# A change to a kernel

A Trainium2 kernel in raw Bass. Each change is traced through the code before it is run; then its result is given, and at the end why.

## The inputs

From the reference program:

~~~python
kernel_name = 'mk_decoder_postln_d1_seqx_r4_6a3bc6'
~~~

The reference program's inputs, by name, type and shape:

~~~text
x: float32 [64, 128, 256]
ctx_1024: float32 [64, 128, 256]
L0_attn_Wq: float32 [256, 256]
L0_attn_Wk: float32 [256, 256]
L0_attn_Wv: float32 [256, 256]
L0_attn_Wf: float32 [256, 256]
L0_attn_bf: float32 [256]
L0_attn_Wg: float32 [256, 256]
L0_attn_Wout: float32 [256, 256]
L0_attn_gamma: float32 [256]
L0_attn_beta: float32 [256]
L0_xattn_Wq: float32 [256, 256]
L0_xattn_bq: float32 [256]
L0_xattn_Wk: float32 [256, 256]
L0_xattn_bk: float32 [256]
L0_xattn_Wv: float32 [256, 256]
L0_xattn_bv: float32 [256]
L0_xattn_Wo: float32 [256, 256]
L0_xattn_bo: float32 [256]
L0_ffn_w_gate: float32 [768, 256]
L0_ffn_w_up: float32 [768, 256]
L0_ffn_w_down: float32 [256, 768]
~~~

## The kernel

This version passes the check below. Parts that the changes do not touch are left out, as marked.

~~~python
from contextlib import ExitStack
import concourse.bass as bass
from concourse import mybir
ALU = mybir.AluOpType
ACT = mybir.ActivationFunctionType
AX = mybir.AxisListType
F32 = mybir.dt.float32
# ... lines 8 to 13 stand in the diff
H, HD = 16, 16
KC = D // P
HALF = 2
HH = H // HALF
FF = 768
FC = FF // P
QBLOCK = 32
EPS = 1e-5
MAGIC = 12582912.0
MAGIC16 = 192.0
QMAX = 32767.0
TINY = 1e-12
SIG_TOP = 65535.0 / 65536.0
class Chain:
    def __init__(self, eng, sem, start=0):
        self.eng, self.sem, self.start, self.n = eng, sem, start, 0
    def did(self, ins):
        ins.then_inc(self.sem, 1)
        self.n += 1
    def wait(self):
        self.eng.wait_ge(self.sem, self.start + self.n)
    def wait_apart(self, seen):
        self.wait()
        self.eng.sem_inc(seen, 1)
# ... lines 38 to 40 left out
def setup_block(nc, t, w):
    with ExitStack() as ctx:
        def sb(name, shape, dt=F32):
            return ctx.enter_context(nc.sbuf_tensor(name, shape, dt))
        def sem(name):
            return ctx.enter_context(nc.semaphore(name))
# ... lines 47 to 61 left out
        loaded = sem("setup_loaded")
# ... lines 63 to 65 left out
        turned = sem("setup_turned")
        taken = sem("setup_taken")
        row_made = sem("setup_row_made")
        NT = 16 // 4 + 2 * FC * KC // 4 + KC * FC // 4
        with nc.Block() as block:
# ... lines 71 to 91 left out
            def _(pool):
                nc.gpsimd.memset(t["ident"][:], 0.0).then_inc(ident_set, 1)
                pool.wait_ge(ident_set, 1)
                nc.gpsimd.affine_select(out=t["ident"][:], in_=t["ident"][:], compare_op=ALU.not_equal, fill=1.0,
                                        base=0, pattern=[[-1, P]], channel_multiplier=1).then_inc(ident_set, 1)
            @block.vector
            def _(dve):
# ... lines 99 to 118 left out
                for raw_, s_, r_, ci, nch in ((rawf, su, ru, cu, 2 * FC), (rawd, sd, rd, cd, KC)):
                    flat = raw_.rearrange("p a c d -> p (a c d)") if raw_ is rawf else raw_.rearrange("p c d -> p (c d)")
                    blocks = flat.rearrange("p (n q) -> p n q", q=QBLOCK)
                    nb = blocks.shape[1]
# ... lines 123 to 127 left out
                    top = t["top_u"] if raw_ is rawf else cdm
# ... lines 129 to 146 left out
                for i in range(4):
                    src = bank()
                    V.tensor_copy(t["w_x"][:, i].rearrange("p k o -> p (k o)"), src[:]).then_inc(taken, 1)
                for hi, lo in ([(t["w_uh"], t["w_ul"])] * (2 * FC * KC // 4) + [(t["w_dh"], t["w_dl"])] * (KC * FC // 4)):
                    src = bank()
# ... lines 152 to 161 left out
                V.tensor_copy(t["top_d"][:], tps[1][:, 0:D]).then_inc(taken, 1)
            @block.tensor
            def _(pe):
                T = nc.tensor
# ... lines 166 to 190 left out
def recurrence_block(nc, t, x_d, o_d):
    T = 8
# ... lines 193 to 198 left out
    IJ = HD * HD
    KEPT = HH - 1
    with ExitStack() as ctx:
        def sb(name, shape, dt=F32):
            return ctx.enter_context(nc.sbuf_tensor(name, shape, dt))
        def sem(name):
            return ctx.enter_context(nc.semaphore(name))
# ... lines 206 to 209 left out
        last = sb("rec_last", [P, IJ * (T + 1)])
# ... lines 211 to 226 left out
        stored = [sem(f"stored{i}") for i in range(2)]
        zeroed = sem("rec_zeroed")
        CR = 2
# ... lines 230 to 244 left out
        with nc.Block() as block:
            @block.sync
            def _(sp):
                for u in range(2):
                    sp.sem_inc(stored[u], 32)
                def load(pair, slot):
                    for k in range(2):
                        sp.dma_start(xin[k * B:(k + 1) * B, slot, :], x_d[:, bass.ds(pair * 2 + k, 1), :]
                                     .rearrange("b a d -> b (a d)")).then_inc(x_loaded[slot], 16)
# ... lines 254 to 402 left out
def attention_block(nc, t, x_d, ctx_d, o_d):
    NP = B // 2
    CR = 2
    NV, NG = 4, 2
    with ExitStack() as ctx:
        def sb(name, shape, dt=F32):
            return ctx.enter_context(nc.sbuf_tensor(name, shape, dt))
        def sem(name):
            return ctx.enter_context(nc.semaphore(name))
        def bank(name):
            return ctx.enter_context(nc.psum_tensor(name, [P, 512], F32))
# ... lines 414 to 466 left out
        with nc.Block() as block:
            @block.sync
            def _(sp):
                def load(pair, slot):
                    rows = bass.ds(2 * pair, 2)
                    for dst, src in ((xs, x_d), (cs, ctx_d), (os_, o_d)):
                        sp.dma_start(dst[:, slot], src[rows].rearrange("b t d -> t b d")).then_inc(a_loaded[slot], 16)
# ... lines 474 to 480 left out
            def _(pe):
                T = nc.tensor
# ... lines 483 to 511 left out
                def shift(n):
                    pe.wait_ge(q["m_ready"], n + 1)
                    wait_if(pe, q["mt_ready"], n)
                    T.transpose(F2H, t["mparts"].rearrange("p a h -> p (a h)"), t["ident_b"][:]).then_inc(q["mt_made"], 1)
# ... lines 516 to 601 left out
            def _(act):
                A = nc.scalar
# ... lines 604 to 617 left out
                def step(p, s, before, front, attn):
# ... lines 619 to 624 left out
                    if attn:
                        act.wait_ge(q["q_flat"], 2 * p)
                        for kc in range(KC):
                            for v in range(NV + NG, HH):
                                A.activation(qm[:, 1 - s, kc, :, v], qT[:, kc].rearrange("p (b n) -> p b n", b=2), ACT.Copy,
                                             scale=t["own"][:, v:v + 1]).then_inc(q["q_maska"], 1)
                    if front:
# ... lines 632 to 635 left out
                        for kc in range(KC):
                            A.activation(ogb[:, kc], F0[:, kc * 2 * P:(kc + 1) * 2 * P], ACT.Identity,
                                         bias=t["beta"][:, kc:kc + 1], scale=t["gamma"][:, kc:kc + 1]).then_inc(q["ogb_ready"], 1)
                    if attn:
                        shift_out(n0)
                    if front:
                        act.wait_ge(q["k_made"], p + 1)
                        for kc in range(KC):
                            A.activation(kT[:, s, kc], F1[:, kc * 2 * P:(kc + 1) * 2 * P], ACT.Identity,
                                         bias=t["bk"][:, kc:kc + 1]).then_inc(q["k_ready"], 1)
# ... lines 646 to 655 left out
                    if front:
# ... lines 657 to 659 left out
                        for kc in range(KC):
                            A.activation(qT[:, kc], F1[:, kc * 2 * P:(kc + 1) * 2 * P], ACT.Identity,
                                         bias=t["bq"][:, kc:kc + 1], scale=1.0 / HD ** 0.5).then_inc(q["q_flat"], 1)
                steps(act, step)
            @block.vector
            def _(dve):
# ... lines 666 to 668 left out
                KF, KA = 5, 6
                def maxima(n, c):
                    for g in range(4):
                        dve.wait_ge(q["s_made"], 4 * n + g + 1)
                        V.tensor_reduce(mneg[:, 4 * g:4 * g + 4], SB[g % 2].rearrange("p (h k) -> p h k", h=4),
                                        AX.X, ALU.max, negate=True).then_inc(q["s_taken"], 1)
                    dve.wait_ge(q["s_taken"], CR + 4 * n + 4)
                    c.did(V.tensor_copy(t["mparts"][:, 0], mneg[:]))
                    c.wait()
                    V.tensor_tensor(t["mparts"][:, 1], mneg[:], t["mparts"][:, 0], ALU.subtract).then_inc(q["m_ready"], 1)
# ... lines 679 to 684 left out
                def residual(n, s, b):
                    dve.wait_ge(q["wo_made"], n + 1)
                    V.tensor_tensor(res2[:], BA[:, 0:D], x1b[:, s, b], ALU.add).then_inc(q["res2_ready"], 1)
                def finish(n, c):
# ... lines 689 to 695 left out
                    x2 = t["x2"][:, bass.ds(n, 1), :].rearrange("p a d -> p (a d)")
# ... lines 697 to 715 left out
                def step(p, s, before, front, attn):
                    n0, so = 2 * p - 2, 1 - s
                    cf = Chain(dve, q["a_front"], KF * p)
# ... lines 719 to 742 left out
                    if front:
                        dve.wait_ge(q["wout_made"], p + 1)
                        V.tensor_tensor(res1.rearrange("p b d -> p (b d)"), xs[:, s].rearrange("p b d -> p (b d)"),
                                        F1[:], ALU.add).then_inc(q["res1_ready"], 1)
# ... lines 747 to 753 left out
                    if front:
                        dve.wait_ge(q["q_flat"], 2 * p + 2)
                        for kc in range(KC):
                            for v in range(NV):
                                V.tensor_scalar(qm[:, s, kc, :, v], qT[:, kc].rearrange("p (b n) -> p b n", b=2),
                                                t["own"][:, v:v + 1], None, ALU.mult).then_inc(q["q_maskv"], 1)
# ... lines 760 to 766 left out
            def _(pool):
                G = nc.gpsimd
                def power(var, v, mv, rs, rstd):
                    pool.wait_ge(var, v)
                    G.tensor_tensor(rs, mv, t["half_pow"][:, 0:rs.shape[1]], ALU.pow).then_inc(rstd, 1)
                def step(p, s, before, front, attn):
                    n0 = 2 * p - 2
                    if has_next(p, front):
                        power(q["var_o"], p + 2, mv_o[:, :, 1], rs_o[:], q["rstd_o"])
                    if front:
                        power(q["var_1"], p + 1, mv_1[:, :, 1], rs_1[:], q["rstd_1"])
                        pool.wait_ge(q["x1_ready"], 2 * p + 2)
                        G.tensor_tensor(x1b[:, s], x1[:], t["bo"][:].unsqueeze(1).to_broadcast([P, 2, D]),
                                        ALU.add).then_inc(q["x1b_ready"], 1)
                    if attn:
                        power(q["var_2"], n0 + 1, mv_2[:, 1:2], rs_2[:], q["rstd_2"])
                    if front:
                        pool.wait_ge(q["q_flat"], 2 * p + 2)
                        pool.sem_inc(q["masks_seen"], 1)
                        for kc in range(KC):
                            for v in range(NV, NV + NG):
                                G.tensor_scalar(qm[:, s, kc, :, v], qT[:, kc].rearrange("p (b n) -> p b n", b=2),
                                                t["own"][:, v:v + 1], 0.0, ALU.mult, ALU.add).then_inc(q["q_maskg"], 1)
                    if attn:
                        power(q["var_2"], n0 + 2, mv_2[:, 1:2], rs_2[:], q["rstd_2"])
                power(q["var_o"], 1, mv_o[:, :, 1], rs_o[:], q["rstd_o"])
                steps(pool, step)
def feedforward_block(nc, t, g_d, u_d, out_d):
# ... lines 795 to 810 stand in the diff
        sc = sb("ff_scales", [P, 16])
        cf = sb("ff_coef", [P, 2 * FC])
        early = ExitStack()
        xq = early.enter_context(nc.sbuf_tensor("ff_xq", [P, NT, 2, KC, TOK], F16))
        S_X, R_X, S_U, S_G, R_U, R_G, S_2, R_2, K_2, S_UO, R_O, K_O = range(12)
        def one(i):
            return sc[:, i:i + 1]
        banks = [ctx.enter_context(nc.psum_tensor(f"ff_bank{i}", [P, 512], F32)) for i in range(6)]
        turnb = [ctx.enter_context(nc.psum_tensor(f"ff_turn{i}", [P, 1024], F16)) for i in range(2)]
        def weights(part, kc, a, c):
            return t[part][:, ((kc * 2 + a) * FC + c) * P:((kc * 2 + a) * FC + c + 1) * P]
        def chunk_products(T, bank_, a, c, tile, done):
            terms = [(wp, xp, kc) for kc in range(KC) for wp, xp in (("w_uh", 0), ("w_uh", 1), ("w_ul", 0))]
            for i, (wp, xp, kc) in enumerate(terms):
# ... lines 825 to 838 stand in the diff
                    V = nc.vector
                    v = Chain(dve, q["vchain"])
                    v.did(V.tensor_reduce(top1[:, 0:1], t["x2_top"][:], AX.X, ALU.max))
                    v.wait()
                    dve.sem_inc(q["part"], 1)
                    dve.wait_ge(q["all"], 1)
                    v.did(V.tensor_scalar(one(S_X), topa[:, 0:1], 1.0 / QMAX, TINY, ALU.mult, ALU.max))
                    v.wait()
# ... lines 847 to 879 stand in the diff
                    v.wait()
                    v.did(V.tensor_reduce(top1[:], topr.rearrange("p (a c) -> p a c", a=2), AX.X, ALU.max))
                    v.wait()
                    dve.sem_inc(q["part"], 1)
                    dve.wait_ge(q["all"], 2)
                    v.did(V.tensor_scalar(topa[:], topa[:], one(S_X), 1.0 / QMAX, ALU.mult, ALU.mult))
                    v.wait()
                    v.did(V.tensor_scalar(sc[:, S_U:S_G + 1], topa[:], TINY, None, ALU.max))
                    v.wait()
                    v.did(V.reciprocal(sc[:, R_U:R_G + 1], sc[:, S_U:S_G + 1]))
                    v.wait()
# ... lines 891 to 893 left out
                    v.wait()
                @block.gpsimd
                def _(pool):
                    pool.wait_ge(q["part"], 1)
                    nc.gpsimd.partition_all_reduce(topa[:, 0:1], top1[:, 0:1], P, RMAX).then_inc(q["all"], 1)
                    pool.wait_ge(q["part"], 2)
                    nc.gpsimd.partition_all_reduce(topa[:], top1[:], P, RMAX).then_inc(q["all"], 1)
                @block.tensor
                def _(pe):
# ... lines 903 to 909 stand in the diff
                                for b in range(BT):
                                    m = T.transpose(turnb[part][:, (kc * BT + b) * P:(kc * BT + b + 1) * P],
                                                    src[:, s, b * D + kc * P:b * D + (kc + 1) * P], t["ident_h"][:])
                            m.then_inc(q["turned"], 1)
                    def products(n):
                        pe.wait_ge(q["kept"], 2 + 2 * n + 2)
                        tile = xq[:, bass.ds(n, 1)].rearrange("p a h k n -> p (a h) k n")
                        for k in range(2 * FC):
                            pe.wait_ge(q["maxed"], n * 2 * FC + k + 1)
                            chunk_products(T, banks[k % 6], k // FC, k % FC, tile, q["made"])
                    turn(0, 0)
                    with pe.Fori(0, NT // 2 - 1) as j:
                        for u in range(2):
                            turn(2 * j + u + 1, (u + 1) % 2)
                            products(2 * j + u)
                    turn(NT - 1, 1)
                    products(NT - 2)
# ... lines 927 to 953 stand in the diff
                        with pe.Fori(0, NT) as n:
                            tile = xq[:, bass.ds(n, 1)].rearrange("p a h k n -> p (a h) k n")
                            for c in range(FC):
                                pe.wait_ge(q["rounded"], n * FC + c + 1)
                                chunk_products(nc.tensor, banks[c], a, c, tile, q["made"])
# ... lines 959 to 1060 stand in the diff
                            v.wait()
                            v.did(V.tensor_scalar(topa[:, 1:2], topa[:, 0:1], one(K_O), 1.0 / QMAX, ALU.mult, ALU.mult))
                            v.wait()
                            v.did(V.tensor_scalar(one(S_UO), topa[:, 1:2], TINY, None, ALU.max))
                            v.wait()
                            v.did(V.reciprocal(one(R_O), one(S_UO)))
# ... lines 1067 to 1094 stand in the diff
        early.close()
# ... lines 1096 to 1116 stand in the diff
                    for s in range(2):
                        sp.sem_inc(stored[s], 16)
                    def load(n, s):
                        sp.dma_start(pin[:, s], u_d[bass.ds(n, 1)].rearrange("a p n -> (a p) n")).then_inc(loaded[s], 16)
                    def store(n, s):
                        sp.wait_ge(q["outs"], BT + BT * (n + 1))
                        sp.dma_start(out_d[bass.ds(n * BT, BT)].rearrange("b t d -> t b d"), ob[:, s]).then_inc(stored[s], 16)
# ... lines 1124 to 1134 stand in the diff
                        store(n, n % 2)
                    for s in range(2):
                        sp.wait_ge(stored[s], 16 + 8 * NT)
# ... lines 1138 to 1153 stand in the diff
                    pe.sem_inc(q["made"], 4)
                    with pe.Fori(0, NT // 2) as j:
                        for u in range(2):
                            n = 2 * j + u
                            pe.wait_ge(q["low"], 4 + 2 * n + 2)
                            for b in range(BT):
                                bank_ = banks[2 * u + b // 2][:, b % 2 * D:(b % 2 + 1) * D]
                                if b % 2 == 0:
                                    pe.wait_ge(q["scaled"], 2 * n + b // 2 + 1)
                                i = 0
                                for c in range(FC):
                                    at = slice(c * TOK + b * S, c * TOK + (b + 1) * S)
                                    for xp, wp in ((hi, "w_dh"), (hi, "w_dl"), (lo, "w_dh")):
                                        m = T.matmul(bank_, xp[:, u, at], t[wp][:, c * D:(c + 1) * D],
                                                     start=(i == 0), stop=(i == 3 * FC - 1))
                                        i += 1
                                if b % 2 == 1:
                                    m.then_inc(q["made"], 1)
# ... lines 1172 to 1215 stand in the diff
                        for b in range(BT):
                            c.did(V.bn_aggr(mv[:, s, b], st[:, s, b]))
# ... lines 1218 to 1245 stand in the diff
            return ctx.enter_context(nc.sbuf_tensor(name, shape, dt))
        NT = B * S // 512
        stats_seen = ctx.enter_context(nc.semaphore("stats_seen"))
        o_d = nc.dram_tensor("rec_scratch", (B, S, D), F32).ap()
        g_d = nc.dram_tensor("gate_scratch", (NT, P, FC * 512), F32).ap()
        u_d = nc.dram_tensor("product_scratch", (NT, P, FC * 512), F32).ap()
        t = {
            "ident": sb("ident", [P, P]), "ident_b": sb("ident_b", [P, P], BF16), "ident_h": sb("ident_h", [P, P], F16),
# ... lines 1254 to 1257 left out
            "x2": sb("x2", [P, B, D]), "x2_top": sb("x2_top", [P, B]),
        }
        with ExitStack() as early:
            def se(name, shape, dt=F32):
                return early.enter_context(nc.sbuf_tensor(name, shape, dt))
# ... lines 1263 to 1299 left out
~~~

## The check

Each version is built for the chip and then run in the instruction-level simulator with its race detector on. The run must end, and the outputs must be finite and agree with the reference within bounds. A version can fail by a data race, a semaphore race, a deadlock, NaN or inf, wrong values, a read of memory that it has not written, or a refusal by the build. The simulator fills memory that was never written with NaN and refuses most reads of bytes that still belong to an earlier tile. The race detector takes semaphore waits and drains, with what follows from them, as order. Queue order serves between TensorE's matmuls and transposes, except in the row-tile case below; on another engine it does not order a compute instruction's write after an earlier compute instruction's read, whatever the distance. It also counts as data races, when nothing orders them, two engines on one PSUM bank and 32-partition quadrant, reads included; two matmuls from different row tiles of one tiling mode into one bank and quadrant; and two Pool instructions in which different Q7 cores both read or both write the same 16 partitions, the cores being counted from each operand's start partition. A wait on an engine's compute instruction covers its earlier compute instructions. Most reads of SBUF or PSUM bytes last written under another tensor's name are refused, padding included.

## Change 1, to the kernel above

~~~diff
--- before.py
+++ after.py
@@ -8,6 +8,7 @@
 F16 = mybir.dt.float16
 BF16 = mybir.dt.bfloat16
 I16 = mybir.dt.int16
+U16 = mybir.dt.uint16
 RMAX = bass.bass_isa.ReduceOp.max
 P = 128
 B, S, D = 64, 128, 256
@@ -795,16 +796,17 @@
     TOK = 512
     NT = B * S // TOK
     BT = TOK // S
-    CR = 2
-    NS = 4
     HC = FC // 2
-    U = 4
+    NG = 2 * NT
+    W = HC * TOK
+    I_MULT = 65536.0
     with ExitStack() as ctx:
         def sb(name, shape, dt=F32):
             return ctx.enter_context(nc.sbuf_tensor(name, shape, dt))
         def sem(name):
             return ctx.enter_context(nc.semaphore(name))
         top = sb("ff_top", [P, 2 * FC, NT])
+        topg = sb("ff_topg", [P, NG])
         topr = sb("ff_topr", [P, 2 * FC])
         top1 = sb("ff_top1", [P, 2])
         topa = sb("ff_topa", [P, 2])
@@ -825,14 +827,12 @@
                 m = T.matmul(bank_[:], weights(wp, kc, a, c), tile[:, xp, kc],
                              start=(i == 0), stop=(i == len(terms) - 1))
             m.then_inc(done, 1)
-        def low16(ap):
-            return ap.bitcast(I16).rearrange("p (n two) -> p n two", two=2)[:, :, 0]
         with ExitStack() as c1:
-            xr = c1.enter_context(nc.sbuf_tensor("s1_round", [P, 2, BT * D], F32))
+            xi = c1.enter_context(nc.sbuf_tensor("s1_whole", [P, 2, BT * D], I16))
             xh = c1.enter_context(nc.sbuf_tensor("s1_high", [P, 2, BT * D], F16))
             xl = c1.enter_context(nc.sbuf_tensor("s1_low", [P, 2, BT * D], F16))
             q = {n: c1.enter_context(nc.semaphore("s1_" + n)) for n in
-                 "part all vchain split turned kept made maxed".split()}
+                 "part all vchain whole high low turned kept made maxed".split()}
             with nc.Block() as block:
                 @block.vector
                 def _(dve):
@@ -847,33 +847,32 @@
                     v.did(V.reciprocal(one(R_X), one(S_X)))
                     v.wait()
                     dve.sem_inc(q["maxed"], 6)
-                    BASE = 3
-                    def split(n, s, base):
-                        w = Chain(dve, q["vchain"], base)
+                    def whole(n, s):
+                        V.tensor_scalar(xi[:, s], t["x2"][:, bass.ds(n * BT, BT), :].rearrange("p b d -> p (b d)"),
+                                        one(R_X), None, ALU.mult).then_inc(q["whole"], 1)
+                    def low(n, s):
+                        dve.wait_ge(q["high"], n + 1)
                         dve.wait_ge(q["turned"], 2 * n + 2)
-                        w.did(V.tensor_scalar(xr[:, s], t["x2"][:, bass.ds(n * BT, BT), :].rearrange("p b d -> p (b d)"),
-                                              one(R_X), MAGIC, ALU.mult, ALU.add))
-                        w.wait()
-                        w.did(V.tensor_scalar(xh[:, s], xr[:, s], MAGIC, None, ALU.subtract))
-                        w.wait()
-                        V.scalar_tensor_tensor(xl[:, s], xr[:, s], MAGIC, xh[:, s], ALU.subtract,
-                                               ALU.subtract).then_inc(q["split"], 1)
-                    def maxima(n):
+                        V.tensor_tensor(xl[:, s], xi[:, s], xh[:, s], ALU.subtract).then_inc(q["low"], 1)
+                    def maxima(n, u, ahead):
                         for k in range(2 * FC):
                             dve.wait_ge(q["made"], n * 2 * FC + k + 1)
                             V.tensor_reduce(top[:, k, bass.ds(n, 1)], banks[k % 6][:], AX.X, ALU.max,
                                             apply_absolute_value=True).then_inc(q["maxed"], 1)
-                    split(0, 0, BASE)
-                    split(1, 1, BASE + 2)
+                            if ahead and k == 1:
+                                whole(n + 2, u)
+                            if ahead and k == 5:
+                                low(n + 2, u)
+                    whole(0, 0)
+                    whole(1, 1)
+                    low(0, 0)
+                    low(1, 1)
                     with dve.Fori(0, (NT - 2) // 2) as j:
                         for u in range(2):
-                            n = 2 * j + u
-                            maxima(n)
-                            split(n + 2, u, BASE + 4 + 4 * j + 2 * u)
-                    maxima(NT - 2)
-                    maxima(NT - 1)
+                            maxima(2 * j + u, u, True)
+                    maxima(NT - 2, 0, False)
+                    maxima(NT - 1, 1, False)
                     dve.wait_ge(q["maxed"], 6 + NT * 2 * FC)
-                    v = Chain(dve, q["vchain"], BASE + 2 * NT)
                     v.did(V.tensor_reduce(topr[:], top[:], AX.X, ALU.max))
                     v.wait()
                     v.did(V.tensor_tensor(topr[:], topr[:], t["top_u"][:], ALU.mult))
@@ -903,7 +902,7 @@
                     T = nc.tensor
                     pe.sem_inc(q["turned"], 4)
                     def turn(n, s):
-                        pe.wait_ge(q["split"], n + 1)
+                        pe.wait_ge(q["low"], n + 1)
                         for part, src in ((0, xh), (1, xl)):
                             pe.wait_ge(q["kept"], 2 * n + part + 1)
                             for kc in range(KC):
@@ -927,27 +926,37 @@
                     products(NT - 1)
                 @block.scalar
                 def _(act):
+                    A = nc.scalar
                     act.sem_inc(q["kept"], 2)
-                    with act.Fori(0, NT) as n:
+                    def high(n, s):
+                        act.wait_ge(q["whole"], n + 1)
+                        act.wait_ge(q["turned"], 2 * n + 1)
+                        A.activation(xh[:, s], xi[:, s], ACT.Copy).then_inc(q["high"], 1)
+                    def keep(n):
                         for part in range(2):
                             act.wait_ge(q["turned"], 4 + 2 * n + part + 1)
-                            nc.scalar.activation(xq[:, bass.ds(n, 1), part].rearrange("p a k n -> p (a k n)"),
-                                                 turnb[part][:], ACT.Copy).then_inc(q["kept"], 1)
+                            A.activation(xq[:, bass.ds(n, 1), part].rearrange("p a k n -> p (a k n)"),
+                                         turnb[part][:], ACT.Copy).then_inc(q["kept"], 1)
+                    high(0, 0)
+                    high(1, 1)
+                    with act.Fori(0, (NT - 2) // 2) as j:
+                        for u in range(2):
+                            keep(2 * j + u)
+                            high(2 * j + u + 2, u)
+                    keep(NT - 2)
+                    keep(NT - 1)
         def middle_sweep(name, a, scratch, pre):
             with ExitStack() as c2:
                 def sb2(nm, shape, dt=F32):
                     return c2.enter_context(nc.sbuf_tensor(name + nm, shape, dt))
-                r = sb2("round", [P, NS, TOK])
-                rf = sb2("whole", [P, NS, TOK])
-                other = sb2("other", [P, NS, TOK])
-                ob = sb2("out", [P, 2, HC * TOK])
-                ib = sb2("in", [P, 2, HC * TOK]) if pre else None
+                whole = sb2("whole", [P, 2, W], I16)
+                other = sb2("other", [P, 2, W], I16 if pre else U16)
+                src = sb2("in" if pre else "sigmoid", [P, 2, W])
+                ob = sb2("out", [P, 2, W])
                 q = {n_: c2.enter_context(nc.semaphore(name + n_)) for n_ in
-                     "made seen rounded floated sigged ready backed chain outs maxed part all".split()}
+                     "made rounded sourced fixed prod maxed chain part all seen".split()}
                 loaded, stored = ([c2.enter_context(nc.semaphore(f"{name}{n_}{i}")) for i in range(2)]
                                   for n_ in ("loaded", "stored"))
-                def place(i, k):
-                    return i * U + k // FC, k % FC, k % NS
                 with nc.Block() as block:
                     @block.tensor
                     def _(pe):
@@ -959,102 +968,75 @@
                     @block.scalar
                     def _(act):
                         A = nc.scalar
-                        def sigmoid(i, k):
-                            n, c, z = place(i, k)
-                            act.wait_ge(q["rounded"], 6 + n * FC + c + 1)
-                            act.wait_ge(q["outs"], n * FC + c + 1)
-                            A.activation(other[:, z], low16(r[:, z]), ACT.Sigmoid,
-                                         scale=one(S_G)).then_inc(q["sigged"], 1)
-                        def floats(i, k):
-                            n, c, z = place(i, k)
-                            act.wait_ge(q["rounded"], 6 + n * FC + c + 1)
-                            act.wait_ge(q["outs"], n * FC + c + 1)
-                            A.activation(rf[:, z], r[:, z], ACT.Copy, bias=-MAGIC).then_inc(q["floated"], 1)
-                        def back(i, k):
-                            n, c, z = place(i, k)
-                            act.wait_ge(q["ready"], n * FC + c + 1)
-                            A.activation(other[:, z], other[:, z], ACT.Copy,
-                                         bias=-(MAGIC if pre else MAGIC16)).then_inc(q["backed"], 1)
-                        first = floats if pre else sigmoid
-                        with act.Fori(0, NT // U) as i:
-                            first(i, 0)
-                            for k in range(U * FC):
-                                if k + 1 < U * FC:
-                                    first(i, k + 1)
-                                back(i, k)
+                        act.sem_inc(q["rounded"], FC)
+                        act.sem_inc(q["prod"], 2)
+                        act.sem_inc(q["fixed"], 2)
+                        def rounds(n, s):
+                            act.wait_ge(q["prod"], 2 * n + s + 1)
+                            for k in range(HC):
+                                c = s * HC + k
+                                act.wait_ge(q["made"], n * FC + c + 1)
+                                A.activation(whole[:, s, k * TOK:(k + 1) * TOK], banks[c][:], ACT.Copy,
+                                             scale=cf[:, a * FC + c:a * FC + c + 1]).then_inc(q["rounded"], 1)
+                        def sigmoid(n, s):
+                            act.wait_ge(q["rounded"], FC + n * FC + (s + 1) * HC)
+                            act.wait_ge(q["fixed"], 2 * n + s + 1)
+                            A.activation(src[:, s], whole[:, s], ACT.Sigmoid, scale=one(S_G)).then_inc(q["sourced"], 1)
+                        with act.Fori(0, NT) as n:
+                            rounds(n, 0)
+                            rounds(n, 1)
+                            if not pre:
+                                sigmoid(n, 0)
+                                sigmoid(n, 1)
                     @block.gpsimd
                     def _(pool):
                         G = nc.gpsimd
-                        def floats(i, k):
-                            n, c, z = place(i, k)
-                            pool.wait_ge(q["rounded"], 6 + n * FC + c + 1)
-                            pool.wait_ge(q["outs"], n * FC + c + 1)
-                            pool.sem_inc(q["seen"], 1)
-                            G.tensor_scalar(rf[:, z], r[:, z], 1.0, -MAGIC, ALU.mult,
-                                            ALU.add).then_inc(q["floated"], 1)
-                        with pool.Fori(0, NT // U) as i:
-                            if not pre:
-                                floats(i, 0)
-                            for k in range(U * FC):
-                                n, c, z = place(i, k)
-                                if not pre and k + 1 < U * FC:
-                                    floats(i, k + 1)
-                                if c % HC == 0:
-                                    pool.wait_ge(stored[c // HC], 16 * (n + 1))
-                                    pool.wait_ge(q["maxed"], n * FC + c + HC)
-                                pool.wait_ge(q["floated"], n * FC + c + 1)
-                                pool.wait_ge(q["backed"], n * FC + c + 1)
-                                G.tensor_tensor(ob[:, c // HC, c % HC * TOK:(c % HC + 1) * TOK], other[:, z],
-                                                rf[:, z], ALU.mult).then_inc(q["outs"], 1)
+                        with pool.Fori(0, NT) as n:
+                            for s in range(2):
+                                if pre:
+                                    pool.wait_ge(loaded[s], 16 * (n + 1))
+                                else:
+                                    pool.wait_ge(q["sourced"], 2 * n + s + 1)
+                                pool.wait_ge(q["prod"], 2 * n + s + 1)
+                                pool.sem_inc(q["seen"], 1)
+                                G.tensor_scalar(other[:, s], src[:, s], one(K_2) if pre else I_MULT, 0.0,
+                                                ALU.mult, ALU.add).then_inc(q["fixed"], 1)
                         pool.wait_ge(q["part"], 1)
                         nc.gpsimd.partition_all_reduce(topa[:, 0:1], top1[:, 0:1], P, RMAX).then_inc(q["all"], 1)
                     @block.vector
                     def _(dve):
                         V = nc.vector
-                        dve.sem_inc(q["rounded"], 6)
-                        dve.sem_inc(q["outs"], NS)
-                        dve.sem_inc(q["maxed"], FC)
-                        def rounded(i, k):
-                            n, c, z = place(i, k)
-                            dve.wait_ge(q["made"], n * FC + c + 1)
-                            dve.wait_ge(q["outs"], n * FC + c + 1)
-                            V.tensor_scalar(r[:, z], banks[c][:], cf[:, a * FC + c:a * FC + c + 1], MAGIC,
-                                            ALU.mult, ALU.add).then_inc(q["rounded"], 1)
-                        def factor(i, k):
-                            n, c, z = place(i, k)
+                        def product(n, s):
+                            dve.wait_ge(q["fixed"], 2 + 2 * n + s + 1)
                             if pre:
-                                if c % HC == 0:
-                                    dve.wait_ge(loaded[c // HC], 16 * (n + 1))
-                                V.tensor_scalar(other[:, z], ib[:, c // HC, c % HC * TOK:(c % HC + 1) * TOK],
-                                                one(K_2), MAGIC, ALU.mult, ALU.add).then_inc(q["ready"], 1)
-                            else:
-                                dve.wait_ge(q["sigged"], n * FC + c + 1)
-                                V.tensor_scalar(other[:, z], other[:, z], SIG_TOP, MAGIC16,
-                                                ALU.min, ALU.add).then_inc(q["ready"], 1)
-                        def largest(i, k):
-                            n, c, z = place(i, k)
-                            dve.wait_ge(q["outs"], NS + n * FC + c + 1)
-                            V.tensor_reduce(top[:, c, bass.ds(n, 1)], ob[:, c // HC, c % HC * TOK:(c % HC + 1) * TOK],
+                                dve.wait_ge(q["rounded"], FC + n * FC + (s + 1) * HC)
+                            dve.wait_ge(q["maxed"], 2 * n + s + 1)
+                            dve.wait_ge(stored[s], 16 * (n + 1))
+                            V.tensor_tensor(ob[:, s], whole[:, s], other[:, s], ALU.mult).then_inc(q["prod"], 1)
+                        def largest(n, s):
+                            dve.wait_ge(q["prod"], 2 + 2 * n + s + 1)
+                            V.tensor_reduce(topg[:, bass.ds(2 * n + s, 1)], ob[:, s],
                                             AX.X, ALU.max, apply_absolute_value=True).then_inc(q["maxed"], 1)
-                        with dve.Fori(0, NT // U) as i:
-                            for k in range(U * FC + 4):
-                                for stage, late in ((rounded, 0), (factor, 2), (largest, 4)):
-                                    if 0 <= k - late < U * FC:
-                                        stage(i, k - late)
-                        dve.wait_ge(q["maxed"], FC + NT * FC)
+                        dve.sem_inc(q["maxed"], 2)
+                        with dve.Fori(0, NT) as n:
+                            product(n, 0)
+                            product(n, 1)
+                            largest(n, 0)
+                            largest(n, 1)
+                        dve.wait_ge(q["maxed"], 2 + NG)
                         v = Chain(dve, q["chain"])
-                        v.did(V.tensor_reduce(top1[:, 0:1], top[:, 0:FC].rearrange("p c n -> p (c n)"), AX.X, ALU.max))
+                        v.did(V.tensor_reduce(top1[:, 0:1], topg[:], AX.X, ALU.max))
                         v.wait()
                         dve.sem_inc(q["part"], 1)
                         dve.wait_ge(q["all"], 1)
                         if not pre:
-                            v.did(V.tensor_scalar(topa[:, 1:2], topa[:, 0:1], one(S_G), 1.0 / QMAX, ALU.mult, ALU.mult))
+                            v.did(V.tensor_scalar(topa[:, 1:2], topa[:, 0:1], one(S_G), 1.0 / (I_MULT * QMAX), ALU.mult, ALU.mult))
                             v.wait()
                             v.did(V.tensor_scalar(one(S_2), topa[:, 1:2], TINY, None, ALU.max))
                             v.wait()
                             v.did(V.reciprocal(one(R_2), one(S_2)))
                             v.wait()
-                            v.did(V.tensor_scalar(one(K_2), one(R_2), one(S_G), None, ALU.mult))
+                            v.did(V.tensor_scalar(one(K_2), one(R_2), one(S_G), 1.0 / I_MULT, ALU.mult, ALU.mult))
                             v.wait()
                         else:
                             v.did(V.tensor_scalar(one(K_O), one(S_U), one(S_2), None, ALU.mult))
@@ -1067,28 +1049,32 @@
                             v.wait()
                             v.did(V.tensor_scalar(one(K_O), one(K_O), one(R_O), None, ALU.mult))
                             v.wait()
+                            v.did(V.tensor_scalar(t["top_d"][:], t["top_d"][:], one(S_UO), None, ALU.mult))
+                            v.wait()
                     @block.sync
                     def _(sp):
                         for s in range(2):
                             sp.sem_inc(stored[s], 16)
                         def part(d, n, s):
-                            return d[bass.ds(n, 1), :, s * HC * TOK:(s + 1) * HC * TOK].rearrange("a p n -> (a p) n")
+                            return d[bass.ds(n, 1), :, s * W:(s + 1) * W].rearrange("a p n -> (a p) n")
                         def load(n, s):
-                            sp.dma_start(ib[:, s], part(scratch[0], n, s)).then_inc(loaded[s], 16)
+                            sp.dma_start(src[:, s], part(scratch[0], n, s)).then_inc(loaded[s], 16)
                         def store(n, s):
-                            sp.wait_ge(q["outs"], NS + FC * n + HC * (s + 1))
+                            sp.wait_ge(q["prod"], 2 + 2 * n + s + 1)
                             sp.dma_start(part(scratch[1], n, s), ob[:, s]).then_inc(stored[s], 16)
                         if pre:
                             load(0, 0)
                             load(0, 1)
                         with sp.Fori(0, NT - 1) as n:
                             for s in range(2):
+                                if pre:
+                                    sp.wait_ge(q["fixed"], 2 + 2 * n + s + 1)
+                                    load(n + 1, s)
                                 store(n, s)
-                                if pre:
-                                    load(n + 1, s)
                         store(NT - 1, 0)
                         store(NT - 1, 1)
                         for s in range(2):
+                            sp.wait_ge(q["maxed"], 2 + NG)
                             sp.wait_ge(stored[s], 16 + 16 * NT)
         middle_sweep("s2_", 1, (None, g_d), False)
         middle_sweep("s3_", 0, (g_d, u_d), True)
@@ -1096,21 +1082,22 @@
         with ExitStack() as c4:
             def sb4(nm, shape, dt=F32):
                 return c4.enter_context(nc.sbuf_tensor("s4_" + nm, shape, dt))
-            W = FC * TOK
-            pin = sb4("in", [P, 2, W])
-            whole = sb4("whole", [P, 2, W])
-            halves = (slice(0, W // 2), slice(W // 2, W))
-            hi = sb4("high", [P, 2, W], F16)
-            lo = sb4("low", [P, 2, W], F16)
+            WT = FC * TOK
+            pin = sb4("in", [P, 2, WT])
+            whole = sb4("whole", [P, 2, WT], I16)
+            hi = sb4("high", [P, 2, WT], F16)
+            lo = sb4("low", [P, 2, WT], F16)
             y = sb4("y", [P, 2, BT * D])
             st = sb4("st", [P, 2, BT, 6])
             mv = sb4("mv", [P, 2, BT, 2])
             rs = sb4("rs", [P, 2, BT])
+            nb = sb4("nb", [P, 2, BT])
             ob = sb4("out", [P, 2, BT, D])
             q = {n_: c4.enter_context(nc.semaphore("s4_" + n_)) for n_ in
-                 "rounded high floated low made scaled var rstd outs chain".split()}
+                 "whole high low made scaled added var rstd shift outs chain".split()}
             loaded, stored = ([c4.enter_context(nc.semaphore(f"s4_{n_}{i}")) for i in range(2)]
                               for n_ in ("loaded", "stored"))
+            halves = (slice(0, WT // 2), slice(WT // 2, WT))
             with nc.Block() as block:
                 @block.sync
                 def _(sp):
@@ -1124,11 +1111,11 @@
                     load(0, 0)
                     load(1, 1)
                     for n in (0, 1):
-                        sp.wait_ge(q["floated"], n + 1)
+                        sp.wait_ge(q["whole"], n + 1)
                         load(n + 2, n)
                     with sp.Fori(0, NT // 2 - 2) as j:
                         for u in range(2):
-                            sp.wait_ge(q["floated"], 2 * j + u + 3)
+                            sp.wait_ge(q["whole"], 2 * j + u + 3)
                             load(2 * j + u + 4, u)
                             store(2 * j + u, u)
                     for n in range(NT - 4, NT):
@@ -1138,16 +1125,26 @@
                 @block.scalar
                 def _(act):
                     A = nc.scalar
-                    with act.Fori(0, NT // 2) as j:
+                    act.sem_inc(q["outs"], BT)
+                    def high(n, u):
+                        act.wait_ge(q["whole"], n + 1)
+                        act.wait_ge(q["made"], 2 * n + 2)
+                        for h in halves:
+                            A.activation(hi[:, u, h], whole[:, u, h], ACT.Copy).then_inc(q["high"], 1)
+                    def normed(n, s, before):
+                        act.wait_ge(stored[s], 16 * (before + 1))
+                        act.wait_ge(q["shift"], n + 1)
+                        for b in range(BT):
+                            A.activation(ob[:, s, b], y[:, s, b * D:(b + 1) * D], ACT.Identity, bias=nb[:, s, b:b + 1],
+                                         scale=rs[:, s, b:b + 1]).then_inc(q["outs"], 1)
+                    high(0, 0)
+                    high(1, 1)
+                    with act.Fori(0, NT // 2 - 1) as j:
                         for u in range(2):
-                            n = 2 * j + u
-                            act.wait_ge(q["rounded"], n + 1)
-                            act.wait_ge(q["low"], 2 * n + 2)
-                            A.activation(whole[:, u], pin[:, u], ACT.Copy, bias=-MAGIC).then_inc(q["floated"], 1)
-                            act.wait_ge(q["floated"], n + 1)
-                            act.wait_ge(q["made"], 2 * n + 2)
-                            for h in halves:
-                                A.activation(hi[:, u, h], whole[:, u, h], ACT.Copy).then_inc(q["high"], 1)
+                            high(2 * j + u + 2, u)
+                            normed(2 * j + u, u, j)
+                    normed(NT - 2, 0, NT // 2 - 1)
+                    normed(NT - 1, 1, NT // 2 - 1)
                 @block.tensor
                 def _(pe):
                     T = nc.tensor
@@ -1172,44 +1169,44 @@
                 @block.gpsimd
                 def _(pool):
                     G = nc.gpsimd
-                    def low(n, s):
-                        for i, h in enumerate(halves):
-                            pool.wait_ge(q["high"], 2 * n + i + 1)
-                            G.tensor_tensor(lo[:, s, h], whole[:, s, h], hi[:, s, h], ALU.subtract).then_inc(q["low"], 1)
+                    def add(n, s):
+                        pool.wait_ge(q["scaled"], 4 + 2 * n + 2)
+                        G.tensor_tensor(y[:, s], y[:, s], t["x2"][:, bass.ds(n * BT, BT), :].rearrange("p b d -> p (b d)"),
+                                        ALU.add).then_inc(q["added"], 1)
                     def power(n, s):
                         pool.wait_ge(q["var"], n + 1)
                         G.tensor_tensor(rs[:, s], mv[:, s, :, 1], t["half_pow"][:, 0:BT], ALU.pow).then_inc(q["rstd"], 1)
-                    pool.sem_inc(q["low"], 4)
-                    low(0, 0)
+                    add(0, 0)
                     with pool.Fori(0, NT // 2 - 1) as j:
                         for u in range(2):
-                            low(2 * j + u + 1, 1 - u)
+                            add(2 * j + u + 1, 1 - u)
                             power(2 * j + u, u)
-                    low(NT - 1, 1)
+                    add(NT - 1, 1)
                     power(NT - 2, 0)
                     power(NT - 1, 1)
                 @block.vector
                 def _(dve):
                     V = nc.vector
                     dve.sem_inc(q["scaled"], 4)
-                    dve.sem_inc(q["outs"], BT)
-                    PER = 1 + 2 * BT
-                    def rounded(s, before):
+                    dve.sem_inc(q["low"], 4)
+                    PER = 2 * BT
+                    def rounded(n, s, before):
                         dve.wait_ge(loaded[s], 16 * (before + 1))
-                        V.tensor_scalar(pin[:, s], pin[:, s], one(K_O), MAGIC, ALU.mult, ALU.add).then_inc(q["rounded"], 1)
-                    def residual(n, s):
-                        c = Chain(dve, q["chain"], n * PER)
+                        V.tensor_scalar(whole[:, s], pin[:, s], one(K_O), None, ALU.mult).then_inc(q["whole"], 1)
+                    def low(n, s):
+                        for i, h in enumerate(halves):
+                            dve.wait_ge(q["high"], 2 * n + i + 1)
+                            V.tensor_tensor(lo[:, s, h], whole[:, s, h], hi[:, s, h], ALU.subtract).then_inc(q["low"], 1)
+                    def scaled(n, s):
                         wait_if(dve, q["outs"], BT * n)
                         for i in range(2):
                             dve.wait_ge(q["made"], 4 + 2 * n + i + 1)
                             V.tensor_tensor(y[:, s, i * 2 * D:(i + 1) * 2 * D].rearrange("p (b d) -> p b d", b=2),
                                             banks[2 * s + i].rearrange("p (b d) -> p b d", b=2),
                                             t["top_d"][:].unsqueeze(1).to_broadcast([P, 2, D]), ALU.mult).then_inc(q["scaled"], 1)
-                        dve.wait_ge(q["scaled"], 4 + 2 * n + 2)
-                        c.did(V.scalar_tensor_tensor(y[:, s], y[:, s], one(S_UO),
-                                                     t["x2"][:, bass.ds(n * BT, BT), :].rearrange("p b d -> p (b d)"),
-                                                     ALU.mult, ALU.add))
-                        c.wait()
+                    def stats(n, s):
+                        c = Chain(dve, q["chain"], n * PER)
+                        dve.wait_ge(q["added"], n + 1)
                         for b in range(BT):
                             c.did(V.bn_stats(st[:, s, b], y[:, s, b * D:(b + 1) * D]))
                         c.wait_apart(t["stats_seen"])
@@ -1218,28 +1215,27 @@
                         c.wait()
                         assert c.n == PER
                         V.tensor_scalar(mv[:, s, :, 1], mv[:, s, :, 1], EPS, None, ALU.add).then_inc(q["var"], 1)
-                    def normed(n, s, before):
-                        dve.wait_ge(stored[s], 16 * (before + 1))
+                    def shift(n, s):
                         dve.wait_ge(q["rstd"], n + 1)
-                        for b in range(BT):
-                            V.tensor_scalar(ob[:, s, b], y[:, s, b * D:(b + 1) * D], mv[:, s, b, 0:1], rs[:, s, b:b + 1],
-                                            ALU.subtract, ALU.mult).then_inc(q["outs"], 1)
-                    def step(n, s, before, first=False, last=False):
-                        if not last:
-                            rounded(s, before + 1)
-                        residual(n, s)
-                        if not first:
-                            normed(n - 1, 1 - s, before - 1 + s)
-                    rounded(0, 0)
-                    rounded(1, 0)
-                    step(0, 0, 0, first=True)
-                    with dve.Fori(0, NT // 2 - 2) as j:
+                        V.scalar_tensor_tensor(nb[:, s], mv[:, s, :, 0], -1.0, rs[:, s], ALU.mult,
+                                               ALU.mult).then_inc(q["shift"], 1)
+                    def step(n, s, before, first=False, ahead=True):
+                        scaled(n, s)
+                        if ahead:
+                            rounded(n + 2, s, before + 1)
+                        stats(n, s)
+                        if ahead:
+                            low(n + 2, s)
+                        shift(n, s)
+                    rounded(0, 0, 0)
+                    rounded(1, 1, 0)
+                    low(0, 0)
+                    low(1, 1)
+                    with dve.Fori(0, NT // 2 - 1) as j:
                         for u in range(2):
-                            step(2 * j + 1 + u, 1 - u, j + u)
-                    step(NT - 3, 1, NT // 2 - 2)
-                    step(NT - 2, 0, NT // 2 - 1, last=True)
-                    step(NT - 1, 1, NT // 2 - 1, last=True)
-                    normed(NT - 1, 1, NT // 2 - 1)
+                            step(2 * j + u, u, j)
+                    step(NT - 2, 0, 0, ahead=False)
+                    step(NT - 1, 1, 0, ahead=False)
 def decoder_layer(nc, x_d, ctx_d, w, out_d):
     with ExitStack() as ctx:
         def sb(name, shape, dt=F32):
~~~

### Trace

1. Inventory of the diff, in order.
   - Constants: `U16`, `NG = 2*NT = 32`, `W = HC*TOK = 1536`, `I_MULT`; new `topg`; `CR`, `NS`, `U` and `low16` removed.
   - Stage 1: F32 `xr` becomes I16 `xi`; `split` becomes DVE `whole`, ACT `high`, DVE `low`; `maxima` interleaves them; `turn` waits on `low`.
   - Middle sweeps: ACT rounds PSUM to I16 and does the sigmoid, Pool makes `other`, DVE multiplies and takes maxima. Semaphores `rounded`, `sourced`, `fixed`, `prod`, `maxed`. `top_d` is scaled by `S_UO` at the end of s3.
   - Final stage: I16 `whole`; DVE does `rounded`, `low`, `scaled`, `stats`, `shift`; Pool does `add`, `power`; ACT does `high`, `normed`; new `nb`.

2. Space shrinks. A middle sweep drops from 49152 to 36864 bytes per partition; in s4, `whole` halves to 12288. `topg` (128 bytes) and `nb` (32 bytes) are small. No sum is needed.

3. Stage 1: may `xi[:, s]` be overwritten while read? `whole(n + 2, u)` follows `made >= 12n + 2`. Those products waited for both `kept` counts of n, hence for `turn(n)`, hence for `low(n)`, which itself waited for `high(n)`. Both readers are done.
   `high(n)` waits `turned >= 2n + 1`: the preset 4 makes that part 0 of turn n-2, and that turn also waited for `low(n-2)`, the other reader of `xh`. `low(n)` waits 2n+2, part 1 of n-2. For n=0 and 1 the preset serves.

4. Stage 1 progress: in `maxima(0)` at k=1 DVE issues whole(2), at k=5 it waits high(2). ACT reaches high(2) after keep(0), which needs only turn(0). PE runs turn(1) from low(1), issued before the loop. The last loop trip (n=13) issues whole and low of 15. `Chain v` stands at 3 after the first three operations and nothing else now increments `vchain`, so its later waits start at 4. Progress holds.

5. Middle sweep, PSUM: `rounded` is preset to 6, and PE waits `n*FC + c + 1`, which is the rounding of (n-1, c). ACT waits `made` for its own bank. No bank is shared in time.

6. Middle sweep buffers. `rounds(n,s)` waits `prod >= 2n+s+1`; with preset 2 this is product(n-1,s), which followed `fixed` and so, in s2, the sigmoid that read `whole`. Pool waits the same count before rewriting `other`. `sigmoid` waits `fixed >= 2n+s+1`, Pool's read of n-1. `product` waits `maxed` and `stored[s] >= 16(n+1)` before rewriting `ob`. In s3 it waits `rounded` too, and the reload of `src` waits `fixed`. All operands are ordered.

7. Is the preset of `fixed` a semaphore race in s3? ACT increments `prod` and then `fixed`, and Pool can pass `prod >= 1` between the two. DVE waits `fixed >= 3`. Without the preset Pool can give at most 2, since its third operation needs `prod >= 3`. So 3 always needs the preset and Pool's first increment. The wait cannot be met by another set.

8. Values: sigmoid times 65536 in U16, with `1.0 / (I_MULT * QMAX)` in `S_2` and `1.0 / I_MULT` in `K_2`, keeps the scale by exact powers of two. The `SIG_TOP` clamp is gone, so a sigmoid that rounds to 65536 rests on the conversion's saturation, on which the Trainium skill does not say. That needs a gate value above roughly 11. The point stays open, with low weight.

9. Final stage, slots. `rounded(n+2, s)` follows `scaled(n)`, whose `made` wait covers matmuls of n and so `low(n)` and `high(n)`. `load(n+2)` waits `whole >= n+1`. `scaled(n)` waits `outs >= 4n`, which with preset 4 is normed(n-2). Overwrites are ordered.

10. Final stage, progress. Can DVE and Pool follow their program orders together? DVE's `step(n)` is `scaled(n)`, `rounded(n+2)`, `stats(n)`, `low(n+2)`, `shift(n)`.
   - DVE step 0: `scaled` is preset to 4, and `scaled(0)` raises it to 6.
   - Pool `add(0, 0)` waits `scaled >= 4 + 0 + 2 = 6`, passes, and raises `added` to 1.
   - DVE `stats(0)` waits `added >= 1`, passes, and raises `var` to 1.
   - DVE `low(2, 0)` waits `high >= 5` and 6. ACT's `high(2, 0)` waits `whole >= 3` (given by rounded(2)) and `made >= 6`, with PE's preset 4 plus the two of n=0. It passes.
   - DVE `shift(0)` waits `rstd >= 1`.

11. Who raises `rstd`? Only Pool's `power(n, s)`. Pool's loop begins with `add(2 * j + u + 1, 1 - u)` and only then `power(2 * j + u, u)`. At j=0, u=0 that is `add(1, 1)`, waiting `scaled >= 4 + 2*1 + 2 = 8`. The count is 6. The next two increments come from `scaled(1, 1)` in DVE's step 1, behind `shift(0)` on the same in-order stream.
   DVE waits for Pool's `power(0)`; Pool waits for DVE's `scaled(1)`.

12. Can anything else break the cycle? `scaled` is incremented only by the preset and in DVE's `scaled`. `rstd` has no preset. The Trainium skill describes the Vector and GpSimd queues as strict FIFO, so neither engine passes its blocked wait. The old code had the lookahead in the other place: Pool's leading call was `low(n+1)`, fed by ACT, and DVE's `normed(n-1)` came after `residual(n)`. The new `shift(n)` sits in step n with no lag, while Pool's `add(n+1)` keeps a lead of one.

13. Consequences for the others: ACT stops in `normed(0)` at `shift >= 1`, the sync queue at the store of 0 at `outs >= 8`, PE later for lack of `low`. No timing escapes this, because the counts are fixed.

14. Weighing: the cycle in step 11 is certain on every schedule at the first trip of the final stage. The clamp in step 8 could only matter to an output that is never finished. No earlier stage shows an unordered access. The forecast is a deadlock between DVE's `shift(0)` and Pool's `add(1, 1)`.

Verdict before the run: it deadlocks (chance of passing: 2 in 100).

### Result

The version deadlocked.

~~~text
DeadlockException: Deadlock detected!
simulate(): machine quiescent with 10 timeline(s) still parked — deadlock:
  Core 0: DVE waits for PL, PL waits for DVE.
  The program has branches, so an instruction said to be still to come may never run.
  Core 0: DVE is stuck at I-5883 (TensorScalarPtr, kernel.py:1220): s4_rstd (Sem222) is 0 and must be >= 1. PL I-5780 (TensorTensor, kernel.py:1178) would add 1, but comes 2 instructions after I-6195, where PL is stuck; 3 more instructions would add to it.
  Core 0: PL is stuck at I-6195 (FusedRegOps, just before kernel.py:1174): s4_scaled (Sem219) is 6 and must be >= 8. DVE I-5838 (TensorTensor, kernel.py:1204) adds 1 on each pass of its loop, and DVE is stuck in that loop at I-5883; 7 more instructions would add to it.
  Core 0: PE is stuck at I-5673 (RegisterAlu, just before kernel.py:1164): s4_low (Sem217) is 10 and must be >= 12. DVE I-5877 (TensorTensor, kernel.py:1199) adds 1 on each pass of its loop, and DVE is stuck in that loop at I-5883; 3 more instructions would add to it.
  Core 0: SP is stuck at I-6184 (FusedRegOps, just before kernel.py:1110): s4
~~~

## Trying a fix

Step 11 found it: DVE at `s4_rstd` 0 of 1 is `shift(0)`; PL at `s4_scaled` 6 of 8 is `add(1, 1)`, ahead of `power(0)`. Running each tile's `add` and `power` together removes Pool's lead and leaves DVE's order alone. The message is cut at SP.

~~~diff
--- before.py
+++ after.py
@@ -1177,12 +1177,8 @@
                         pool.wait_ge(q["var"], n + 1)
                         G.tensor_tensor(rs[:, s], mv[:, s, :, 1], t["half_pow"][:, 0:BT], ALU.pow).then_inc(q["rstd"], 1)
-                    add(0, 0)
-                    with pool.Fori(0, NT // 2 - 1) as j:
+                    with pool.Fori(0, NT // 2) as j:
                         for u in range(2):
-                            add(2 * j + u + 1, 1 - u)
+                            add(2 * j + u, u)
                             power(2 * j + u, u)
-                    add(NT - 1, 1)
-                    power(NT - 2, 0)
-                    power(NT - 1, 1)
                 @block.vector
                 def _(dve):
~~~

`add(n)` needs `scaled` at 6 + 2n, given by `scaled(n)`, and `power(n)` needs `var(n)`, which follows; `shift(n)` then passes. Eight trips of two cover all 16 tiles, and every count stays. `rs` and `y` remain guarded through `outs`. Risks lie in what the stop hid: final values and the conversions to I16 and U16. Chance of passing: 80 in 100.

The patched version passed the check.

The run confirms that the order of Pool's calls, set against DVE's, was the fault in the final stage, and that the outputs agree on the check's inputs; the patched version was not run on a chip. The patch cures the cycle. Pool's lead of one tile goes, which DVE's order never allowed to run. Giving `shift` a lag of one tile on DVE would be another place to mend, not tried here. It would serve only if `shift(n)` still came before `low(n + 3)`: ACT's `high(n + 3)`, which `low(n + 3)` awaits, stands behind `normed(n)`, which waits for `shift(n)`. Left as the last call of the step, the lagged `shift` would close a cycle with ACT.

## Why change 1 failed

The deciding rule is in the code's counts and program order: neither engine can reach its own increment past its blocked wait. The Trainium skill's page on TensorE adds that these queues are FIFO. Before the change Pool's leading call `low` was fed by ACT, and `normed(n - 1)` came after `residual(n)`, so the lead of one did no harm. A chip would hang too, by the code's counts; not run.

The trace in hindsight. Step 11 decided it, and the run of the patched version bears it out. Step 2 is partly false: "A middle sweep drops from 49152 to 36864 bytes per partition" holds for s3 only. s2 had no `ib` buffer, so it went from 36864 to 36864. Step 13's shortage of `low` for PE is confirmed; its claim for the sync queue is borne out in place, since the message has SP stuck just before line 1110, the `dma_start` of `store`, but the message breaks off before the counts and names no wait of ACT. Step 8's open doubt about the missing `SIG_TOP` clamp is also present in the patched version, which passes on the check's inputs; that says nothing about a gate value above about 11.8, where 65536 times the sigmoid passes 65535.5, or about a chip. Steps 3 to 7 and 9 are consistent with the pass.

To carry over. When work moves between two in-order engines in a software pipeline, run the program orders together for the first trips: an engine that leads by one tile must not need the other's next tile before it gives what the other waits for ahead of making that tile.
